# A change to a kernel

A Trainium2 kernel in raw Bass. Each change is traced through the code before it is run; then its result is given, and at the end why.

## The kernel

This version passes the check below. Parts that the changes do not touch are left out, as marked.

~~~python
from contextlib import ExitStack
import concourse.bass as bass
from concourse import mybir
F32 = mybir.dt.float32
F32R = mybir.dt.float32r
I32 = mybir.dt.int32
ALU = mybir.AluOpType
ACT = mybir.ActivationFunctionType
AX_X = mybir.AxisListType.X
P = 128
BANK = 512
EPS = 1e-5
DMA_INC = 16
HALF_LOWEST = -3.0e38
PAD_FROM = 96
STRIP = 32
class Shapes:
    def __init__(self, x_tiles, ctx_t, w_proj, w_out, mask):
# ... lines 19 to 23 left out
        self.batches, self.keys = mask.shape
# ... lines 25 to 27 left out
        self.row = self.heads * self.keys
        self.half = self.row // 2
# ... lines 30 to 32 left out
        self.kept_half = self.kept_row // 2
        self.slot = self.keys + self.keys % 2
        self.main = P // self.batches
        self.rest = self.keys - self.main
        self.rest_toks = self.batches * self.rest
        self.rest_rows = self.heads * self.rest
        self.key_t = -(-self.row // P)
        self.per_batch = self.tiles // self.batches
        assert self.toks == self.batches * self.keys and self.half <= BANK and self.heads % 2 == 0
        assert 2 * self.toks <= BANK and self.model <= BANK and self.dim_t == self.model_t == 4
        assert 0 < self.rest_toks <= STRIP and self.rest_rows <= P and self.heads * self.main == (self.key_t - 1) * P
        assert self.batches == 2 and self.kept % 2 == 0 and self.heads // 2 * self.slot <= BANK
def build(nc, x_tiles, x_rows, ctx_t, wk, wq_t, wv, wo, mask, gamma, beta, out, turned):
# ... lines 46 to 52 stand in the diff
    FREE_VW = 3
    FULL_PROJ, FULL_OUT = 3, 2
    RESTS_OF_VECTOR = (USES - 1,)
    STRIPS = P // STRIP
    NPAIRS = T // 2
    A11, A12, A22, S1, S2, S3, S4 = range(7)
# ... lines 59 to 61 left out
    KT = s.model_t // 2
    T_ORDER = (T1, T3, T2, T4)
# ... lines 64 to 67 left out
    with ExitStack() as stack:
        def sb(name, shape, dt=F32):
            return stack.enter_context(nc.sbuf_tensor(name, shape, dt))
        def sem(name):
            return stack.enter_context(nc.semaphore(name))
# ... lines 73 to 87 left out
        with ExitStack() as late:
            def lt(name, shape, dt=F32):
                return late.enter_context(nc.sbuf_tensor(name, shape, dt))
            xo_lo0 = lt("xo_lo0", [P, 7, KT, P], F32R)
            x_sum = lt("x_sum", [P, 4, KT, P])
            xo_hi0 = lt("xo_hi0", [P, 7, KT, P], F32R)
            xo_lo1 = lt("xo_lo1", [P, 7, KT, P], F32R)
# ... lines 95 to 101 stand in the diff
        with ExitStack() as raw:
            w_proj_sb = [raw.enter_context(nc.sbuf_tensor(f"w_proj{n}", [P, s.dim_t, s.ctx_t, P], F32))
                         for n in range(W_RING)]
# ... lines 105 to 116 left out
        def vw_and_proj(name, n):
            with ExitStack() as early:
                early.enter_context(nc.sbuf_tensor(f"vw_first{n}", [P, FREE_VW, s.batches, s.model], F32R))
                w_proj_hi.append(early.enter_context(nc.sbuf_tensor(f"w_proj_hi{n}", [P, s.dim_t, s.ctx_t, P], F32R)))
            with ExitStack() as early:
                early.enter_context(nc.sbuf_tensor(f"vw_taken{n}", [P, FREE_VW, s.batches, s.model], F32R))
# ... lines 123 to 130 left out
        with ExitStack() as spare:
            first_keys = spare.enter_context(nc.sbuf_tensor("first_keys", [P, s.dim_t, s.toks], F32))
# ... lines 133 to 137 left out
        t_hi1 = sb("t_hi1", [P, 3, KT, s.kept_half], F32R)
        sb("gap13", [P, 3 * KT * (s.half - s.kept_half)])
        t_hi, t_lo = [t_hi0, t_hi1], [t_lo0, t_lo1]
# ... lines 141 to 148 stand in the diff
        inv_sums = sb("inv_sums", [P, H])
        stats = sb("stats", [P, 15])
        mean_var = [sb(f"mean_var{n}", [P, 2]) for n in range(2)]
        rstd0 = sb("rstd0", [P, 1])
        with ExitStack() as early:
            def et(name, shape, dt=F32):
                return early.enter_context(nc.sbuf_tensor(name, shape, dt))
# ... lines 156 to 158 left out
            wo_lo_late = et("wo_lo_late", [P, s.model_t, s.dim_t, P], F32R)
            v_rest = [et(f"v_rest{n}", [P, s.dim_t, STRIP]) for n in range(2)]
            ctx_turned = et("ctx_turned", [P, s.ctx_t, s.toks])
# ... lines 162 to 170 stand in the diff
        kv_full = [prob1[:, 0:s.kept_row].rearrange("p (m k) -> p m k", m=s.dim_t),
# ... lines 172 to 178 stand in the diff
        pairs = [stack.enter_context(nc.psum_tensor(f"pair{n}", [P, 2, 512], F32)) for n in range(4)]
        ps_scores = pairs[1::-1]
        bank_a = ps_scores[0][:, 0, :]
        ps_pt = pairs[2]
        pt_blocks = ps_pt[:, :, :].rearrange("p a n -> p (a n)")[:, 0:s.key_t * P]\
# ... lines 184 to 187 left out
        HALF_HEADS = s.heads // 2
        slots = [pair[:, :, 0:HALF_HEADS * s.slot].rearrange("p a (h k) -> p a h k", k=s.slot) for pair in ps_scores]
        (scores_a, scores_e), (kept_a, kept_e) = [[slots[0][:, n, :, 0:keys] for n in range(2)] for keys in (s.keys, s.kept)]
# ... lines 191 to 209 left out
        pe_pt, pe_out = sem("pe_pt"), sem("pe_out")
# ... lines 211 to 214 left out
        act_exp, act_pt_hi = sem("act_exp"), sem("act_pt_hi")
# ... lines 216 to 218 left out
        act_exp_a, act_seed, act_x_in = sem("act_exp_a"), sem("act_seed"), sem("act_x_in")
        dve_mask, dve_ctx_lo, dve_o_lo = sem("dve_mask"), sem("dve_ctx_lo"), sem("dve_o_lo")
        dve_kv_lo, dve_rest = sem("dve_kv_lo"), sem("dve_rest")
        dve_a_lo, dve_vw_lo = sem("dve_a_lo"), sem("dve_vw_lo")
        dve_max, dve_inv, dve_prob = sem("dve_max"), sem("dve_inv"), sem("dve_prob")
        dve_pt_lo, dve_resid, dve_stats, dve_mv = sem("dve_pt_lo"), sem("dve_resid"), sem("dve_stats"), sem("dve_mv")
        pool_eps, dve_t, dve_t_lo = sem("pool_eps"), sem("dve_t"), sem("dve_t_lo")
        dve_comb, dve_half_max = sem("dve_comb"), sem("dve_half_max")
        dve_rel, dve_first_keys, act_last_key = sem("dve_rel"), sem("dve_first_keys"), sem("act_last_key")
        dve_centred, dve_last = sem("dve_centred"), sem("dve_last")
        pool_const, pool_p_lo = sem("pool_const"), sem("pool_p_lo")
        pool_rstd, pool_out = sem("pool_rstd"), sem("pool_out")
        pool_sum, pool_xo_lo = sem("pool_sum"), sem("pool_xo_lo")
# ... lines 232 to 238 stand in the diff
        def apart(p):
            return p < APART
# ... lines 241 to 244 left out
        def keys_put(p):
            return 3 if apart(p) else 4 if batch_of(p) == 0 else 6
# ... lines 247 to 274 left out
        def head_cols(t, half, h):
            rows = t[:, 2 * half:2 * half + 2, :, h * s.kept:(h + 1) * s.kept]
            apart = s.kept_row + (place(h, 1) - h) * s.kept
# ... lines 278 to 282 left out
        def block_of(chunk, tile, half):
            cols = slice(half * KT * P, (half + 1) * KT * P)
            return xt_in[chunk % XT_RING][:, tile, cols].rearrange("p (k q) -> p k q", q=P)
# ... lines 286 to 309 left out
        def mains_of(t):
            return t.rearrange("p (j k) -> p j k", k=2 * s.keys)[:, :, s.rest:s.rest + P]
# ... lines 312 to 327 left out
        def xo_lo_done(p, n):
            return SPLITS * p + n
# ... lines 330 to 352 left out
        def steps_of(n):
            at = T_ORDER.index(n)
# ... lines 355 to 358 left out
        def x_first(i):
            return FIRST_ON_X <= i <= T - 4 and i % 2 == 0
        def x_ahead(i):
            return sum(x_first(j) for j in range(i))
# ... lines 363 to 371 stand in the diff
            return 2 * p // s.per_batch
        def new_batch(p):
            return 2 * p % s.per_batch == 0
# ... lines 375 to 377 left out
        def _(sp):
            xt_v = x_tiles.rearrange("t p k q -> p t (k q)")
            x_v = x_rows.rearrange("(t p) n -> p t n", p=P)
            def load_xt(c):
                if c < XT_RING:
                    sp.wait_ge(dve_first_keys, 2)
# ... lines 384 to 395 left out
            def load_w_proj(u):
                src = (wk, wv)[u // H][u % H]
# ... lines 398 to 407 left out
            def load_w_out(u):
                src = (wq_t, wo)[u // H][u % H]
                if u >= W_RING:
                    sp.wait_ge(pe_outp, 2 * (u - W_RING + 1))
                if u == 0:
                    for half in range(2):
                        sp.dma_start(half_cols(w_out_sb[0], half), half_cols(src, half)).then_inc(ld_third[half], DMA_INC)
                else:
                    sp.dma_start(w_out_sb[u % W_RING][:, :, :, :], src).then_inc(ld_w_out[u % W_RING], DMA_INC)
            def store(t):
                sp.wait_ge(pool_out, t + 1)
                if t == LAST - 1:
                    sp.wait_ge(dve_last, 1)
# ... lines 421 to 440 stand in the diff
                sp.dma_start(rest_rows[place(h, 0) * rest_of:(place(h, 0) + 1) * rest_of, :, :],
                             strip_sb[0:rest_of, :, :]).then_inc(ld_rest, DMA_INC)
                for n in range(2):
                    b = 1 - n
                    to = place(h + n, b) * rest_of
                    sp.dma_start(rest_rows[to:to + rest_of, b, :], strip_sb[rest_of:2 * rest_of, n, :])\
                      .then_inc(ld_rest, DMA_INC)
            sp.dma_start(ctx_sb[:, :, :], ctx_t).then_inc(ld_ctx, DMA_INC)
            load_w_proj(0)
            for u in range(USES):
# ... lines 451 to 457 left out
                if u == H:
                    sp.dma_start(gamma_sb[:, :], gamma.partition_broadcast(P)).then_inc(ld_gamma, DMA_INC)
                    sp.dma_start(beta_sb[:, :], beta.partition_broadcast(P)).then_inc(ld_beta, DMA_INC)
# ... lines 461 to 464 left out
            sp.wait_ge(pe_outp, 2 * USES)
# ... lines 466 to 468 left out
                load_xt(c)
            for p in range(2, NPAIRS):
# ... lines 471 to 482 stand in the diff
                    sp.wait_ge(dve_last, 2)
                    sp.dma_start(out[t * P:(t + 1) * P, 0:COLS], out_sb[t % OUT_RING][:, 0:COLS])\
                      .then_inc(stored[t % OUT_RING], DMA_INC)
                else:
                    store(t)
            for n in range(OUT_RING):
                sp.wait_ge(stored[n], DMA_INC * len(range(n, T, OUT_RING)))
            sp.wait_ge(stored_last, DMA_INC)
        @block.tensor
        def _(pe):
            def open_gaps_of_e():
                pe.wait_ge(dve_prob, T - 1)
# ... lines 495 to 621 left out
            def first_product(p):
# ... lines 623 to 625 left out
                pe.wait_ge(pool_xo_lo, xo_lo_done(p, 1))
                product(p, kept_a, A11, right(a_hi, b, 0, 0), right(a_lo, b, 0, 0), False)
# ... lines 628 to 634 stand in the diff
                    pe.wait_ge(dve_comb, sums_before(p))
                product(p, kept_b, S2, t_at(t_hi, a_hi, T2, b), t_at(t_lo, a_lo, T2, b), apart(p))
            def product_s1(p):
# ... lines 638 to 644 stand in the diff
            def first_products(p):
                first_product(p)
                if apart(p):
# ... lines 648 to 654 left out
                pe.wait_ge(act_a11, p + 1)
                product(p, kept_a, A12, right(a_hi, b, 1, 0), right(a_lo, b, 1, 0), False)
# ... lines 657 to 663 stand in the diff
                product_s4(p)
                product_on_b(p)
            def product_s4(p):
                b = batch_of(p)
                pe.wait_ge(dve_comb, sums_before(p) + (2 if apart(p) else 1))
                product(p, kept_d if apart(p) else kept_e, S4, right(a_hi, b, 1, 1), right(a_lo, b, 1, 1), apart(p))
            def product_on_b(p):
                b = batch_of(p)
                pe.wait_ge(pool_xo_lo, xo_lo_done(p, 4))
                pe.wait_ge(dve_comb, sums_before(p) + (3 if apart(p) else 2))
                product(p, kept_b, A22, t_at(t_hi, a_hi, T4, b), t_at(t_lo, a_lo, T4, b), False)
# ... lines 675 to 681 stand in the diff
                for j in range(s.key_t - 1):
                    pe.transpose(ps_pt[:, j // 4, (j % 4) * P:(j % 4 + 1) * P], mains_of(prob[i % 2][:, :])[:, j, :],
# ... lines 684 to 687 left out
                mm.then_inc(pe_pt, 1)
            def rows_of(j):
                return P if j < s.key_t - 1 else s.rest_rows
            def out_rows(i):
                b = i // s.per_batch
                on_x = x_first(i)
                pe.wait_ge(dve_pt_lo, i + 1)
# ... lines 695 to 757 left out
            for p in range(2, NPAIRS):
# ... lines 759 to 765 left out
                    last_products(p)
                else:
# ... lines 768 to 774 stand in the diff
                    transpose_prob(a - 1)
                out_rows(a - 2)
# ... lines 777 to 783 left out
        def _(act):
            for w, ld, to in ((wk[0], ld_first, w_proj_sb[0]), (wk[1], ld_second, w_proj_sb[1])):
                for m in range(0, s.dim_t, 2):
                    act.dma_start(tile_cols(to, m), tile_cols(w, m)).then_inc(ld[m], DMA_INC)
# ... lines 788 to 805 left out
            def round_kv(u):
                if u >= 2:
                    act.wait_ge(pe_outp, 2 * (u - 1))
                to = first_keys if u == 0 else kv_full[u] if whole_out(u) else kv_split(u)
# ... lines 810 to 838 left out
            def split_rest(b):
                if b == 0:
                    act.wait_ge(ld_rest, strips_moved(H // 2))
                    act.wait_ge(dve_t_lo, len(T_PARTS))
                act.activation(vw_hi[0:s.rest_rows, s.key_t - 1, b, :], rest_rows[0:s.rest_rows, b, :], ACT.Copy)\
                   .then_inc(act_vw_hi, 1)
            def last_keys(p):
                act.wait_ge(dve_mask, 1)
                at = batch_of(p) * s.keys + s.kept
# ... lines 848 to 859 left out
                for heads in places:
                    over = low if len(heads.shape) == 2 else low.unsqueeze(1)
                    act.activation(heads, over.to_broadcast(list(heads.shape)), ACT.Copy, scale=2.0)\
                       .then_inc(act_last_key, 1)
            def seed(p):
                if p == 0:
                    act.wait_ge(dve_t, s.batches * T_STEPS[T4])
                    act.wait_ge(dve_t_lo, t_no[T2, s.batches - 1])
                    act.wait_ge(dve_mask, 1)
                else:
                    act.wait_ge(act_exp_a, p)
                b = batch_of(p)
# ... lines 872 to 893 stand in the diff
            def exps_second(p):
                i = 2 * p + 1
                act.wait_ge(dve_max, i + 1)
                for h in range(H):
                    cols = slice(h * s.keys, (h + 1) * s.keys)
                    src = c2[:, cols] if apart(p) else scores_bd[:, h // HALF_HEADS, h % HALF_HEADS, :]
                    e = act.activation(prob[i % 2][:, cols], src, ACT.Exp,
                                       bias=neg_max[i % 2][:, h:h + 1], accum_out=sums[i % 2][:, h:h + 1])
                e.then_inc(act_exp, 1)
            def round_t(n, b):
                act.wait_ge(dve_t, t_done(n, b))
                act.activation(t_at(t_hi, a_hi, n, b), t_sum(n, b), ACT.Copy).then_inc(act_t_hi, 1)
            def round_blocks(p):
# ... lines 907 to 921 left out
            def round_first_sums(p):
                act.wait_ge(pool_sum, 4 * p + 2)
                act.activation(xo_hi[p % 2][:, S1:S2 + 1, :, :], x_sum[:, 0:2, :, :], ACT.Copy).then_inc(act_xo_hi, 1)
            def round_later_sums(p):
                act.wait_ge(pool_sum, 4 * p + 4)
                act.activation(xo_hi[p % 2][:, S3:S4 + 1, :, :], x_sum[:, 2:4, :, :], ACT.Copy).then_inc(act_xo_hi, 1)
            def copy_a11(p):
                act.wait_ge(pe_prod, PRODUCTS * p + 1)
                if p > APART:
                    act.wait_ge(act_exp, 2 * p)
                elif p == APART:
                    act.wait_ge(dve_comb, sums_before(p))
                elif p > 0:
                    act.wait_ge(dve_comb, sums_before(p - 1) + 1)
                act.activation(kept_heads(s1[:, :]) if apart(p) else kept_b, kept_a, ACT.Copy).then_inc(act_a11, 1)
            def copy_s1(p):
                act.wait_ge(pe_prod, s1_done(p))
# ... lines 939 to 955 stand in the diff
                act.wait_ge(pool_rstd, i + 1)
                act.wait_ge(dve_centred, i + 1)
                act.activation(c, c, ACT.Copy, scale=rstd[i % 2][:, 0:1]).then_inc(act_scaled, 1)
            def scale_first_half(i):
# ... lines 960 to 962 left out
                act.activation(c, c, ACT.Copy, scale=rstd[i % 2][:, 0:1]).then_inc(act_scaled, 1)
            def put_x(i):
                c = i // CHUNK
                act.wait_ge(ld_x[c % X_RING], use(c, X_RING))
                act.wait_ge(dve_centred, i - 1)
                act.activation(ps_out[:, i % 2, 0:s.model], x_in[c % X_RING][:, i % CHUNK, :], ACT.Copy).then_inc(act_x_in, 1)
# ... lines 969 to 1025 left out
            exps_first(1)
            split_rest(1)
            last_keys(2)
# ... lines 1029 to 1069 stand in the diff
            split_pt(T - 1)
            scale(T - 3)
            scale_first_half(T - 2)
            act.wait_ge(dve_last, 3)
            act.dma_start(out[LAST * P:T * P, COLS:s.model], out_sb[LAST % OUT_RING][:, COLS:s.model])\
               .then_inc(stored_last, DMA_INC)
        @block.vector
        def _(dve):
            def relate_ctx():
                dve.wait_ge(ld_ctx, DMA_INC)
                for b in range(s.batches):
                    keys = ctx_sb[:, :, b * s.keys:(b + 1) * s.keys]
# ... lines 1082 to 1089 left out
            def relate_first_keys():
                for half in range(2):
                    tiles = slice(2 * half, 2 * half + 2)
                    keys = by_batch(first_keys[:, tiles, :])
# ... lines 1094 to 1101 left out
            def split_w_out(u, halves=range(2)):
                to = w_out_lo[u % W_RING] if u < H else values_lo(u)
# ... lines 1104 to 1167 left out
            def combine_first(p):
                if apart(p):
                    add_u2(p)
                add_w2(p)
# ... lines 1172 to 1186 left out
            def combine_c22(p):
                dve.wait_ge(pe_prod, s3_done(p))
                if apart(p):
                    dve.wait_ge(dve_comb, sums_before(p) + 2)
                if p > 0:
                    dve.wait_ge(act_exp, 2 * p)
                if apart(p):
                    dve.tensor_tensor(kept_of(c2[:, s.half:s.row]), kept_b, kept_heads(w2), ALU.add).then_inc(dve_comb, 1)
                else:
                    dve.tensor_tensor(kept_d, kept_b, kept_heads(s1[:, :]), ALU.add).then_inc(dve_comb, 1)
# ... lines 1197 to 1200 left out
            def max_c11(p):
                a = 2 * p
                dve.wait_ge(pe_prod, c11_done(p))
                if p > 0:
                    dve.wait_ge(act_exp, a - 1)
                max_of(neg_max[a % 2][:, 0:HALF_HEADS], scores_a).then_inc(dve_half_max, 1)
            def combine_c12(p):
                if apart(p):
                    add_c12(p)
                max_c12(p)
# ... lines 1211 to 1223 left out
            def combine_c21(p):
                if apart(p):
                    add_c21(p)
                max_c2(p)
# ... lines 1228 to 1230 left out
            def max_c2(p):
                a = 2 * p
                to = neg_max[(a + 1) % 2][:, :]
# ... lines 1234 to 1239 left out
                dve.wait_ge(act_last_key, keys_put(p))
                if apart(p):
                    max_of(to, by_keys(c2[:, :])).then_inc(dve_max, 1)
                else:
                    max_of(to.rearrange("p (a h) -> p a h", a=2), scores_bd).then_inc(dve_max, 1)
            def normalise(i):
                inv = beyond_e if inverse_on_e(i) else beyond_d
                dve.wait_ge(act_exp, i + 1)
                if i > 0:
                    dve.wait_ge(dve_prob, i)
                dve.reciprocal(inv, sums[i % 2][:, :]).then_inc(dve_inv, 1)
                dve.wait_ge(dve_inv, i + 1)
                scales = inv.rearrange("p (j n) -> p j n", n=2).unsqueeze(3)
                if i >= 2 and by_transfer(i - 2):
                    dve.wait_ge(dve_turn, turn_no(i - 2) + 1)
                elif i >= 2:
                    dve.wait_ge(pe_pt, pt_no(i - 2) + 1)
                dve.tensor_tensor(prob_rest[i % 2][:, 0:s.rest_rows].rearrange("p (j n k) -> p j n k", n=2, k=s.rest),
                                  ends_of(prob[i % 2][:, :], H // 2), scales.to_broadcast([P, H // 2, 2, s.rest]), ALU.mult)
                mains = mains_of(prob[i % 2][:, :]).rearrange("p j (n k) -> p j n k", n=2)
                dve.tensor_tensor(mains, mains, scales.to_broadcast([P, H // 2, 2, s.main]), ALU.mult)\
# ... lines 1261 to 1277 stand in the diff
                c = i // CHUNK
                dve.wait_ge(pe_out, i + 1)
                dve.wait_ge(ld_x[c % X_RING], use(c, X_RING))
                dve.wait_ge(dve_centred, i)
                y = ps_out[:, i % 2, 0:s.model]
                dve.tensor_tensor(y, ps_out[:, i % 2, 0:s.model], x_in[c % X_RING][:, i % CHUNK, :], ALU.add)\
                   .then_inc(dve_resid, 1)
# ... lines 1285 to 1287 left out
            def moments(i):
                y = ps_out[:, i % 2, 0:s.model]
                if x_first(i):
                    dve.wait_ge(pe_out, i + 1)
                    dve.wait_ge(dve_centred, i)
                else:
                    dve.wait_ge(dve_resid, x_behind(i + 1))
                if i == 0:
                    dve.wait_ge(pool_eps, 1)
                dve.bn_stats(stats[:, 6:12], y).then_inc(dve_stats, 1)
                dve.wait_ge(dve_stats, i + 1)
                aggregate(i, stats[:, 6:15])
# ... lines 1300 to 1303 left out
            def centre(i, y):
                mv = mean_var[i % 2]
                dve.wait_ge(dve_mv, i + 1)
                if i == 0:
                    dve.wait_ge(ld_gamma, DMA_INC)
                    dve.wait_ge(pool_rest, s.batches)
                if i >= 2:
                    dve.wait_ge(pool_out, i - 1)
                dve.scalar_tensor_tensor(out=centred[i % 2][:, :], in0=y, scalar=mv[:, 0:1], in1=gamma_sb[:, :],
                                         op0=ALU.subtract, op1=ALU.mult).then_inc(dve_centred, 1)
# ... lines 1314 to 1390 left out
            combine_first(1)
            max_c11(1)
# ... lines 1393 to 1399 stand in the diff
            split_pt(1)
            residual(0)
            moments(0)
            odd_bank, even_bank = ps_out[:, 1, 0:s.model], ps_out[:, 0, 0:s.model]
            for p in range(2, NPAIRS):
                a = 2 * p
                if p == 2:
# ... lines 1407 to 1415 left out
                    residual(a - 3)
                    moments(a - 3)
# ... lines 1418 to 1452 stand in the diff
            residual(T - 2)
            layer_norm(T - 2)
# ... lines 1455 to 1461 left out
        def _(pool):
# ... lines 1463 to 1470 left out
            def inverse_deviation(i):
                pool.wait_ge(dve_mv, i + 1)
                if i >= 2:
                    pool.wait_ge(act_scaled, i - 1)
                pool.tensor_tensor(rstd[i % 2][:, :], mean_var[i % 2][:, 1:2], minus_half[:, :], ALU.pow).then_inc(pool_rstd, 1)
            def shift(i):
                pool.wait_ge(act_scaled, i + 1)
                if i >= OUT_RING:
                    pool.wait_ge(stored[i % OUT_RING], DMA_INC * (i // OUT_RING))
                pool.tensor_tensor(out_sb[i % OUT_RING][:, :], centred[i % 2][:, :], beta_sb[:, :], ALU.add)\
                    .then_inc(pool_out, 1)
# ... lines 1482 to 1489 left out
            def first_block_sum(p):
                c = p
                a21, a22 = block_of(c, 1, 0), block_of(c, 1, 1)
                pool.wait_ge(ld_xt[c % XT_RING], use(c, XT_RING))
                if p == 0:
                    pool.wait_ge(pe_proj, 2 * (USES - 2))
                else:
                    pool.wait_ge(act_xo_hi, SPLITS * p)
# ... lines 1498 to 1512 stand in the diff
                    pool.wait_ge(pe_prod, PRODUCTS * (p - 1))
                elif p == 1:
# ... lines 1515 to 1518 left out
                src = xt_in[c % XT_RING][:, 0, :].rearrange("p (b k q) -> p b k q", b=2, q=P) if count == 2 \
                    else block_of(c, 1, 1).unsqueeze(1)
                blocks = slice(block, block + count)
                pool.tensor_tensor(xo_lo[p % 2][:, blocks, :, :], src, xo_hi[p % 2][:, blocks, :, :].bitcast(F32),
                                   ALU.subtract).then_inc(pool_xo_lo, 1)
            def split_sums(p, block, rounded):
                pool.wait_ge(act_xo_hi, SPLITS * p + rounded)
                blocks, at = slice(block, block + 2), block - S1
                pool.tensor_tensor(xo_lo[p % 2][:, blocks, :, :], x_sum[:, at:at + 2, :, :],
                                   xo_hi[p % 2][:, blocks, :, :].bitcast(F32), ALU.subtract).then_inc(pool_xo_lo, 1)
            def split_rest(b):
                pool.wait_ge(act_vw_hi, 2 * H + b + 1)
                pool.tensor_tensor(vw_lo[0:s.rest_rows, s.key_t - 1, b, :], rest_rows[0:s.rest_rows, b, :],
                                   vw_hi[0:s.rest_rows, s.key_t - 1, b, :].bitcast(F32), ALU.subtract)\
                    .then_inc(pool_rest, 1)
# ... lines 1534 to 1568 left out
            split_sums(0, S3, 4)
            split_block(0, A22, 1, 2)
# ... lines 1571 to 1594 stand in the diff
                    shift(i)
                elif i < LAST:
                    shift_first_half(i)
def kernel(x, ctx_768, mask_BxS2_if1, L0_xattn_Wq, L0_xattn_Wk, L0_xattn_Wv, L0_xattn_Wo, L0_xattn_gamma,
# ... lines 1599 to 1603 left out
    _, keys, ctx_width = ctx_768.shape
# ... lines 1605 to 1628 left out
    arrays = {name: np.ascontiguousarray(a) for name, a in arrays.items()}
    nc = bacc.Bacc("TRN2", target_bir_lowering=False, num_devices=1, dynamic_dma_scratch_size=1024)
# ... lines 1631 to 1637 stand in the diff
~~~

## The check

Each version is built for the chip and then run in the instruction-level simulator with its race detector on. The run must end, and the outputs must be finite and agree with the reference within bounds. A version can fail by a data race, a semaphore race, a deadlock, NaN or inf, wrong values, a read of memory that it has not written, or a refusal by the build. The simulator fills memory that was never written with NaN and refuses most reads of bytes that still belong to an earlier tile.

## Change 1, to the kernel above

~~~diff
--- before.py
+++ after.py
@@ -46,7 +46,8 @@
     s = Shapes(x_tiles, ctx_t, wk, wo, mask)
     T, H, USES = s.tiles, s.heads, 2 * s.heads
     W_RING, XT_RING, X_RING, OUT_RING = 3, 2, 3, 3
-    FIRST_TURNED, FIRST_ON_X = 3, 2
+    FIRST_TURNED, FIRST_ON_X = (6, 3), 2
+    EVEN_BY_TRANSFER = 4
     CHUNK = 2
     CHUNKS = T // CHUNK
     WARM_UP = 8
@@ -95,7 +96,7 @@
             lt("gap0", [P, 256])
             xo_hi1 = lt("xo_hi1", [P, 7, KT, P], F32R)
             lt("gap1", [P, 256])
-            blocks_t = lt("blocks_t", [P, STRIPS, s.key_t, STRIP])
+            blocks_odd = lt("blocks_odd", [P, STRIPS, s.key_t, STRIP])
             lt("gap3", [P, s.row + P - s.key_t * P])
             x_in = [lt(f"x_in{n}", [P, CHUNK, s.model]) for n in range(X_RING)]
             xo_hi, xo_lo = [xo_hi0, xo_hi1], [xo_lo0, xo_lo1]
@@ -141,8 +142,8 @@
         with ExitStack() as early:
             strip_sb = early.enter_context(nc.sbuf_tensor("strip_sb", [P, 2, s.model], F32))
         c12 = sb("c12", [P, s.half])
-        prob_rest = [sb("prob_rest0", [P, s.rest_rows]), sb("prob_rest1", [P, P])]
-        sb("gap2", [P, 288 - s.rest_rows - P])
+        prob_rest = [sb(f"prob_rest{n}", [P, P]) for n in range(2)]
+        sb("gap2", [P, 288 - 2 * P])
         prob1 = sb("prob1", [P, s.row])
         neg_max = [sb(f"neg_max{n}", [P, H]) for n in range(2)]
         sums = [sb(f"sums{n}", [P, H]) for n in range(2)]
@@ -162,9 +163,11 @@
             rest_rows = et("rest_rows", [P, s.batches, s.model])
             wo_lo_even = et("wo_lo_even", [P, s.model_t, s.dim_t, P], F32R)
             assert s.dim_t * s.model_t * P <= 2 * s.batches * s.model
-        c2 = sb("c2", [P, s.row])
-        u2_w2 = sb("u2_w2", [P, 2, s.kept_half])
-        sb("gap14", [P, 2 * (s.half - s.kept_half)])
+        with ExitStack() as early:
+            c2 = early.enter_context(nc.sbuf_tensor("c2", [P, s.row], F32))
+            u2_w2 = early.enter_context(nc.sbuf_tensor("u2_w2", [P, 2, s.kept_half], F32))
+        blocks_t = [sb("blocks_even", [P, STRIPS, s.key_t, STRIP]), blocks_odd]
+        prob_t_even = sb("prob_t_even", [P, STRIPS, s.key_t, STRIP])
         u2, w2 = u2_w2[:, 0, :], u2_w2[:, 1, :]
         prob = [sb("prob0", [P, s.row]), prob1]
         assert s.dim_t * s.kept_toks == s.kept_row
@@ -172,7 +175,7 @@
                    second_keys[:, :].rearrange("p (m k) -> p m k", m=s.dim_t)]
         pt_hi = [sb(f"pt_hi{n}", [P, s.key_t, P], F32R) for n in range(2)]
         pt_lo = [sb(f"pt_lo{n}", [P, s.key_t, P], F32R) for n in range(2)]
-        prob_t = sb("prob_t", [P, STRIPS, s.key_t, STRIP])
+        prob_t = [prob_t_even, sb("prob_t_odd", [P, STRIPS, s.key_t, STRIP])]
         centred = [sb(f"centred{n}", [P, s.model]) for n in range(2)]
         out_sb = [sb(f"out_sb{n}", [P, s.model]) for n in range(OUT_RING)]
         rstd = [rstd0, sb("rstd1", [P, 1])]
@@ -232,7 +235,8 @@
         pool_o_lo, pool_v_rest, pool_turned = sem("pool_o_lo"), sem("pool_v_rest"), sem("pool_turned")
         pool_rest = sem("pool_rest")
         dve_zero, dve_turn, act_turn = sem("dve_zero"), sem("dve_turn"), sem("act_turn")
-        kept_turn, ld_turn = sem("kept_turn"), sem("ld_turn")
+        kept_turn = [sem(f"kept_turn{n}") for n in range(2)]
+        ld_turn = [sem(f"ld_turn{n}") for n in range(2)]
         LAST = T - 1
         COLS = s.model // 2
         last_ae = ps_scores[0][:, :, 0:COLS]
@@ -363,9 +367,23 @@
         def x_behind(i):
             return i - x_ahead(i)
         def by_transfer(i):
-            return i % 2 == 1 and FIRST_TURNED <= i <= T - 4
+            return FIRST_TURNED[i % 2] <= i <= T - 4
         def turn_no(i):
-            return (i - FIRST_TURNED) // 2
+            return sum(by_transfer(j) for j in range(i))
+        def same_side_no(i):
+            return (i - FIRST_TURNED[i % 2]) // 2
+        def out_of_banks(i):
+            return by_transfer(i) and i % 2 == 1
+        def taken_no(i):
+            return sum(by_transfer(j) and not out_of_banks(j) for j in range(i))
+        def by_strips(t):
+            return t[:, :, :].rearrange("p t (a q) -> p t a q", q=STRIP)
+        def landed(i):
+            return prob_t[i % 2][:, :, :, :].rearrange("p a t q -> p t a q")
+        def bank_free(i):
+            return i - 1 if out_of_banks(i - 1) else i
+        def a22_early(p):
+            return p >= EVEN_BY_TRANSFER
         def pt_no(i):
             return sum(not by_transfer(j) for j in range(i))
         def batch_of(p):
@@ -421,20 +439,25 @@
                 sp.dma_start(out[t * P:(t + 1) * P, :], out_sb[t % OUT_RING][:, :])\
                   .then_inc(stored[t % OUT_RING], DMA_INC)
             def keep_blocks(i):
+                side = i % 2
                 sp.wait_ge(dve_turn, turn_no(i) + 1)
-                if i > FIRST_TURNED:
-                    sp.wait_ge(ld_turn, STRIPS * DMA_INC * turn_no(i))
-                sp.dma_start(turned.rearrange("g a j f -> (a j) g f"),
-                             blocks_t[:, :, :, :].rearrange("p g t q -> p g (t q)")).then_inc(kept_turn, DMA_INC)
+                if i > FIRST_TURNED[side]:
+                    sp.wait_ge(ld_turn[side], STRIPS * DMA_INC * same_side_no(i))
+                sp.dma_start(turned[side].rearrange("g a j f -> (a j) g f"),
+                             blocks_t[side][:, :, :, :].rearrange("p g t q -> p g (t q)"))\
+                  .then_inc(kept_turn[side], DMA_INC)
             def load_turned(i):
-                sp.wait_ge(kept_turn, DMA_INC * (turn_no(i) + 1))
-                if i == FIRST_TURNED:
+                side = i % 2
+                sp.wait_ge(kept_turn[side], DMA_INC * (same_side_no(i) + 1))
+                if i == FIRST_TURNED[side]:
                     sp.wait_ge(pool_rest, s.batches)
-                else:
-                    sp.wait_ge(act_turn, turn_no(i))
+                elif out_of_banks(i):
+                    sp.wait_ge(dve_pt_lo, i - 1)
+                else:
+                    sp.wait_ge(act_turn, taken_no(i - 2) + 1)
                 for g in range(STRIPS):
-                    sp.dma_start(prob_t[g * STRIP:(g + 1) * STRIP, :, :, :].rearrange("p a t q -> p a (t q)"),
-                                 turned[g].rearrange("a j f -> j a f")).then_inc(ld_turn, DMA_INC)
+                    sp.dma_start(prob_t[side][g * STRIP:(g + 1) * STRIP, :, :, :].rearrange("p a t q -> p a (t q)"),
+                                 turned[side, g].rearrange("a j f -> j a f")).then_inc(ld_turn[side], DMA_INC)
             def move_strips(pair):
                 h, rest_of = 2 * pair, s.rest
                 sp.wait_ge(act_strip, pair + 1)
@@ -471,12 +494,14 @@
                 a = 2 * p
                 if p + 2 < CHUNKS:
                     load_xt(p + 2)
-                if by_transfer(a - 1):
-                    keep_blocks(a - 1)
-                    load_turned(a - 1)
+                moved = [i for i in (a - 1, a) if by_transfer(i)]
+                for i in moved:
+                    keep_blocks(i)
+                for i in moved:
+                    load_turned(i)
+                store(a - 4)
                 if X_RING <= p + 1 < CHUNKS:
                     load_x(p + 1)
-                store(a - 4)
                 store(a - 3)
             for t in range(T - 4, T):
                 if t == LAST:
@@ -628,7 +653,7 @@
             def product_s2(p):
                 b = batch_of(p)
                 pe.wait_ge(act_xo_hi, SPLITS * p + 3)
-                pe.wait_ge(pool_xo_lo, xo_lo_done(p, 2))
+                pe.wait_ge(pool_xo_lo, xo_lo_done(p, 3 if a22_early(p) else 2))
                 if not apart(p):
                     pe.wait_ge(act_a11, p + 1)
                 elif p > 0:
@@ -638,7 +663,7 @@
                 b = batch_of(p)
                 if not apart(p):
                     pe.wait_ge(act_xo_hi, SPLITS * p + 3)
-                    pe.wait_ge(pool_xo_lo, xo_lo_done(p, 2))
+                    pe.wait_ge(pool_xo_lo, xo_lo_done(p, 3 if a22_early(p) else 2))
                     pe.wait_ge(dve_prob, 2 * p - 1)
                     pe.wait_ge(act_last_key, keys_put(p))
                 product(p, kept_d if apart(p) else kept_e, S1, t_at(t_hi, a_hi, T1, b), t_at(t_lo, a_lo, T1, b))
@@ -657,7 +682,7 @@
             def product_s3(p):
                 b = batch_of(p)
                 pe.wait_ge(act_xo_hi, SPLITS * p + 4)
-                pe.wait_ge(pool_xo_lo, xo_lo_done(p, 3))
+                pe.wait_ge(pool_xo_lo, xo_lo_done(p, 4 if a22_early(p) else 3))
                 pe.wait_ge(dve_comb, sums_before(p) + 1)
                 product(p, kept_b, S3, t_at(t_hi, a_hi, T3, b), t_at(t_lo, a_lo, T3, b), apart(p))
             def last_products(p):
@@ -675,7 +700,7 @@
             def transpose_prob(i):
                 pe.wait_ge(dve_prob, i + 1)
                 if i >= 1:
-                    pe.wait_ge(dve_pt_lo, i)
+                    pe.wait_ge(dve_pt_lo, bank_free(i))
                 else:
                     pe.wait_ge(dve_vw_lo, 2 * H)
                     pe.wait_ge(act_strip, H // 2)
@@ -768,7 +793,8 @@
                     product_on_a(p)
                     product_s3(p)
                     product_s4(p)
-                    transpose_prob(a - 2)
+                    if not by_transfer(a - 2):
+                        transpose_prob(a - 2)
                     product_on_b(p)
                     out_rows(a - 3)
                 if p == NPAIRS - 1:
@@ -872,22 +898,28 @@
                 low = mask_low[:, b * s.keys:(b + 1) * s.keys].unsqueeze(1).to_broadcast([P, HALF_HEADS, s.keys])
                 act.activation(scores_a, low, ACT.Copy, scale=2.0).then_inc(act_seed, 1)
             def exps_first(p):
+                exps_of_a(p)
+                if p + 1 < NPAIRS:
+                    seed(p + 1)
+                if p == 0:
+                    last_keys(0)
+                    round_later_sums(1)
+                elif p == 2:
+                    round_later_sums(p + 1)
+                exps_of_e(p)
+            def exps_of_a(p):
                 i = 2 * p
                 act.wait_ge(dve_half_max, p + 1)
-                for h in range(H):
-                    if h == H // 2:
-                        e.then_inc(act_exp_a, 1)
-                        if p + 1 < NPAIRS:
-                            seed(p + 1)
-                        if p == 0:
-                            last_keys(0)
-                            round_later_sums(1)
-                        elif 2 <= p < NPAIRS - 1:
-                            round_later_sums(p + 1)
-                        act.wait_ge(dve_max, i + 1)
+                for h in range(HALF_HEADS):
+                    e = act.activation(prob[i % 2][:, h * s.keys:(h + 1) * s.keys], scores_a[:, h, :], ACT.Exp,
+                                       bias=neg_max[i % 2][:, h:h + 1], accum_out=sums[i % 2][:, h:h + 1])
+                e.then_inc(act_exp_a, 1)
+            def exps_of_e(p):
+                i = 2 * p
+                act.wait_ge(dve_max, i + 1)
+                for h in range(HALF_HEADS, H):
                     at = h % HALF_HEADS * s.keys
-                    src = scores_a[:, h, :] if h < HALF_HEADS else c12[:, at:at + s.keys] if apart(p) \
-                        else scores_e[:, h - HALF_HEADS, :]
+                    src = c12[:, at:at + s.keys] if apart(p) else scores_e[:, h - HALF_HEADS, :]
                     e = act.activation(prob[i % 2][:, h * s.keys:(h + 1) * s.keys], src, ACT.Exp,
                                        bias=neg_max[i % 2][:, h:h + 1], accum_out=sums[i % 2][:, h:h + 1])
                 e.then_inc(act_exp, 1)
@@ -939,17 +971,21 @@
                 act.wait_ge(dve_comb, sums_before(p))
                 act.activation(kept_heads(s1[:, :]), kept_e, ACT.Copy).then_inc(act_s1, 1)
             def take_turned(i):
-                act.wait_ge(ld_turn, STRIPS * DMA_INC * (turn_no(i) + 1))
-                act.wait_ge(dve_pt_lo, i)
-                src = prob_t[:, :, :, :].rearrange("p a t q -> p t a q")
-                act.activation(pt_blocks.rearrange("p t (a q) -> p t a q", q=STRIP), src, ACT.Copy).then_inc(act_turn, 1)
+                act.wait_ge(ld_turn[i % 2], STRIPS * DMA_INC * (same_side_no(i) + 1))
+                act.wait_ge(dve_pt_lo, bank_free(i))
+                act.activation(pt_blocks.rearrange("p t (a q) -> p t a q", q=STRIP), landed(i), ACT.Copy)\
+                   .then_inc(act_turn, 1)
             def split_pt(i):
-                if by_transfer(i):
-                    act.wait_ge(act_turn, turn_no(i) + 1)
-                else:
-                    act.wait_ge(pe_pt, pt_no(i) + 1)
                 if i >= 2:
                     act.wait_ge(pe_out, i - 1)
+                if out_of_banks(i):
+                    act.wait_ge(ld_turn[i % 2], STRIPS * DMA_INC * (same_side_no(i) + 1))
+                    act.activation(by_strips(pt_hi[i % 2]), landed(i), ACT.Copy).then_inc(act_pt_hi, 1)
+                    return
+                if by_transfer(i):
+                    act.wait_ge(act_turn, taken_no(i) + 1)
+                else:
+                    act.wait_ge(pe_pt, pt_no(i) + 1)
                 act.activation(pt_hi[i % 2][:, :, :], pt_blocks, ACT.Copy).then_inc(act_pt_hi, 1)
             def scale(i):
                 c = centred[i % 2][:, :]
@@ -1029,41 +1065,42 @@
             copy_a11(2)
             split_pt(1)
             exps_second(1)
-            for p in range(2, NPAIRS):
+            copy_s1(2)
+            split_pt(2)
+            put_x(2)
+            round_blocks(3)
+            scale(0)
+            round_first_sums(3)
+            exps_first(2)
+            exps_second(2)
+            for p in range(3, NPAIRS):
                 a = 2 * p
-                if p > 2:
-                    copy_a11(p)
+                copy_a11(p)
                 copy_s1(p)
-                if p > 2:
+                if p == 3:
                     scale(a - 5)
-                if by_transfer(a - 3):
-                    take_turned(a - 3)
-                    split_pt(a - 3)
-                if p == 2:
-                    split_pt(a - 2)
-                    put_x(a - 2)
                 if p + 1 < NPAIRS:
                     round_blocks(p + 1)
+                split_pt(a - 3)
                 if p == 3:
+                    split_pt(a - 2)
+                put_x(a - 2)
+                exps_of_a(p)
+                if by_transfer(a - 2):
+                    take_turned(a - 2)
+                    split_pt(a - 2)
+                exps_of_e(p)
+                scale(a - 4)
+                if p + 1 < NPAIRS:
                     round_first_sums(p + 1)
-                    split_pt(a - 2)
-                    scale(a - 4)
-                    put_x(a - 2)
-                else:
-                    scale(a - 4)
-                    if p + 1 < NPAIRS:
-                        round_first_sums(p + 1)
-                if p > 3:
-                    put_x(a - 2)
-                    split_pt(a - 2)
-                exps_first(p)
-                if p == NPAIRS - 1:
+                    seed(p + 1)
+                    round_later_sums(p + 1)
+                else:
                     split_pt(a - 1)
                 exps_second(p)
-                if p > 2 and p + 1 == NPAIRS:
-                    scale(a - 3)
                 if p + 1 < NPAIRS and new_batch(p + 1):
                     last_keys(p + 1)
+                scale(a - 3)
             split_pt(T - 2)
             last_x()
             scale(T - 4)
@@ -1261,17 +1298,21 @@
                    .then_inc(dve_prob, 1)
             def turn_blocks(i):
                 dve.wait_ge(dve_prob, i + 1)
-                if i == FIRST_TURNED:
-                    dve.wait_ge(dve_zero, 1)
-                else:
-                    dve.wait_ge(kept_turn, DMA_INC * turn_no(i))
-                to = blocks_t[:, :, :, :].rearrange("p g t q -> p t g q")
-                main = mains_of(prob[1][:, :]).rearrange("p t (g k) -> p t g k", k=STRIP)
+                if i == FIRST_TURNED[i % 2]:
+                    dve.wait_ge(dve_zero, 2)
+                else:
+                    dve.wait_ge(kept_turn[i % 2], DMA_INC * same_side_no(i))
+                to = blocks_t[i % 2][:, :, :, :].rearrange("p g t q -> p t g q")
+                main = mains_of(prob[i % 2][:, :]).rearrange("p t (g k) -> p t g k", k=STRIP)
                 dve.transpose(to[:, 0:s.key_t - 1, :, :], main)
-                dve.transpose(to[:, s.key_t - 1, :, :], prob_rest[1][:, :].rearrange("p (g k) -> p g k", k=STRIP))\
+                dve.transpose(to[:, s.key_t - 1, :, :], prob_rest[i % 2][:, :].rearrange("p (g k) -> p g k", k=STRIP))\
                    .then_inc(dve_turn, 1)
             def split_pt(i):
                 dve.wait_ge(act_pt_hi, i + 1)
+                if out_of_banks(i):
+                    dve.tensor_tensor(by_strips(pt_lo[i % 2]), landed(i), by_strips(pt_hi[i % 2]).bitcast(F32),
+                                      ALU.subtract).then_inc(dve_pt_lo, 1)
+                    return
                 dve.tensor_tensor(pt_lo[i % 2][:, :, :], pt_blocks, pt_hi[i % 2][:, :, :].bitcast(F32),
                                   ALU.subtract).then_inc(dve_pt_lo, 1)
             def residual(i):
@@ -1393,7 +1434,8 @@
             combine_c22(1)
             split_pt(0)
             normalise(1)
-            dve.memset(prob_rest[1][:, s.rest_rows:P], 0.0).then_inc(dve_zero, 1)
+            for n in range(2):
+                dve.memset(prob_rest[n][:, s.rest_rows:P], 0.0).then_inc(dve_zero, 1)
             combine_c12(1)
             combine_c21(1)
             normalise(2)
@@ -1418,35 +1460,48 @@
                     centre(a - 3, odd_bank)
                     normalise(a)
                     continue
+                if p == 3:
+                    combine_first(p)
+                    moments(a - 4)
+                    split_pt(a - 3)
+                    max_c11(p)
+                    combine_c22(p)
+                    centre(a - 4, even_bank)
+                    normalise(a - 1)
+                    turn_blocks(a - 1)
+                    split_pt(a - 2)
+                    combine_c12(p)
+                    combine_c21(p)
+                    normalise(a)
+                    turn_blocks(a)
+                    residual(a - 3)
+                    moments(a - 3)
+                    centre(a - 3, odd_bank)
+                    continue
+                moments(a - 4)
+                normalise(a - 1)
                 combine_first(p)
-                if p == 3:
-                    moments(a - 4)
-                split_pt(a - 3)
+                centre(a - 4, even_bank)
                 max_c11(p)
                 combine_c22(p)
-                if p == 3:
-                    centre(a - 4, even_bank)
-                normalise(a - 1)
+                split_pt(a - 3)
+                combine_c12(p)
                 if by_transfer(a - 1):
                     turn_blocks(a - 1)
+                combine_c21(p)
                 split_pt(a - 2)
-                combine_c12(p)
-                combine_c21(p)
-                if p == NPAIRS - 1:
-                    normalise(a)
+                normalise(a)
+                if by_transfer(a):
+                    turn_blocks(a)
                 residual(a - 3)
                 if p == NPAIRS - 1:
                     split_pt(a - 1)
                 moments(a - 3)
                 centre(a - 3, odd_bank)
-                if p == NPAIRS - 1:
-                    normalise(a + 1)
-                    moments(a - 2)
-                    split_pt(a)
-                else:
-                    normalise(a)
-                    moments(a - 2)
-                centre(a - 2, even_bank)
+            normalise(T - 1)
+            moments(T - 4)
+            split_pt(T - 2)
+            centre(T - 4, even_bank)
             residual(T - 3)
             layer_norm(T - 3)
             split_pt(T - 1)
@@ -1498,15 +1553,16 @@
                     pool.wait_ge(pool_xo_lo, xo_lo_done(p, 0))
                 pool.tensor_tensor(x_sum[:, 0, :, :], a21, a22, ALU.add).then_inc(pool_sum, 1)
             def later_block_sums(p):
-                c = p
-                a11, a12 = block_of(c, 0, 0), block_of(c, 0, 1)
-                a21 = block_of(c, 1, 0)
-                sum1, sum2, sum3, sum4 = [x_sum[:, n, :, :] for n in range(4)]
+                second_block_sum(p)
+                last_block_sums(p)
+            def second_block_sum(p):
                 pool.wait_ge(pool_sum, 4 * p + 1)
-                pool.tensor_tensor(sum2, sum1, a11, ALU.subtract).then_inc(pool_sum, 1)
-                pool.tensor_tensor(sum3, a11, a21, ALU.subtract).then_inc(pool_sum, 1)
+                pool.tensor_tensor(x_sum[:, 1, :, :], x_sum[:, 0, :, :], block_of(p, 0, 0), ALU.subtract).then_inc(pool_sum, 1)
+            def last_block_sums(p):
+                a11, a12, a21 = block_of(p, 0, 0), block_of(p, 0, 1), block_of(p, 1, 0)
+                pool.tensor_tensor(x_sum[:, 2, :, :], a11, a21, ALU.subtract).then_inc(pool_sum, 1)
                 pool.wait_ge(pool_sum, 4 * p + 2)
-                pool.tensor_tensor(sum4, a12, sum2, ALU.subtract).then_inc(pool_sum, 1)
+                pool.tensor_tensor(x_sum[:, 3, :, :], a12, x_sum[:, 1, :, :], ALU.subtract).then_inc(pool_sum, 1)
             def split_block(p, block, count, rounded):
                 c = p
                 if p >= 2:
@@ -1571,24 +1627,38 @@
             pool.wait_ge(ld_beta, DMA_INC)
             for p in range(NPAIRS):
                 a = 2 * p
-                if a >= 4:
-                    inverse_deviation(a - 4)
-                if p + 1 < NPAIRS:
+                if p + 1 < EVEN_BY_TRANSFER:
+                    if a >= 4:
+                        inverse_deviation(a - 4)
                     block_sums(p + 1)
                     if p == 1:
                         split_rest(0)
                     split_block(p + 1, A11, 2, 1)
                     split_sums(p + 1, S1, 3)
                     split_sums(p + 1, S3, 4)
-                if a >= 4:
-                    shift(a - 4)
-                    inverse_deviation(a - 3)
+                    if a >= 4:
+                        shift(a - 4)
+                        inverse_deviation(a - 3)
+                    split_block(p + 1, A22, 1, 2)
+                    if p == 1:
+                        split_rest(1)
+                    if a >= 4:
+                        shift(a - 3)
+                    continue
                 if p + 1 < NPAIRS:
+                    split_block(p + 1, A11, 2, 1)
+                    first_block_sum(p + 1)
+                    second_block_sum(p + 1)
                     split_block(p + 1, A22, 1, 2)
-                if p == 1:
-                    split_rest(1)
-                if a >= 4:
-                    shift(a - 3)
+                inverse_deviation(a - 4)
+                if p + 1 < NPAIRS:
+                    last_block_sums(p + 1)
+                    split_sums(p + 1, S1, 3)
+                shift(a - 4)
+                inverse_deviation(a - 3)
+                if p + 1 < NPAIRS:
+                    split_sums(p + 1, S3, 4)
+                shift(a - 3)
             for i in range(T - 4, T):
                 inverse_deviation(i)
                 if i < LAST - 1:
@@ -1631,7 +1701,7 @@
     aps = {n: nc.dram_tensor(n, a.shape, mybir.dt.from_np(a.dtype), kind="ExternalInput").ap()
            for n, a in arrays.items()}
     out = nc.dram_tensor("out", (batches * queries, model), F32, kind="ExternalOutput").ap()
-    turned = nc.dram_tensor("turned", (4, 4, 32, 160), F32, kind="Internal").ap()
+    turned = nc.dram_tensor("turned", (2, 4, 4, 32, 160), F32, kind="Internal").ap()
     build(nc, out=out, turned=turned, **aps)
     result = run_bass_kernel_spmd(nc, [arrays], core_ids=[0])
     return result.results[0]["out"].reshape(batches, queries, model)
~~~

### Trace

1. Hunks in order.
- Constants: `FIRST_TURNED = (6, 3)`, `EVEN_BY_TRANSFER = 4`.
- SBUF: `blocks_t` becomes `blocks_odd`; `prob_rest` is two [P,128] tiles; `gap2` shrinks; `c2` and `u2_w2` become early aliases of `blocks_even` and `prob_t_even`; `prob_t` is a pair.
- Semaphores: `kept_turn`, `ld_turn` per side.
- Helpers: `turn_no`, `same_side_no`, `taken_no`, `bank_free`, `out_of_banks`.
- SP: two keeps, then two loads; `store(a - 4)` moves before `load_x`.
- PE: `xo_lo` counts; `bank_free`; no transpose of transferred even tiles.
- ACT: `exps_first` split; odd tiles go from `prob_t` straight to `pt_hi`; loop reordered.
- DVE: two memsets, both sides turned, `normalise(a - 1)` moved earlier.
- Pool: A22 split becomes second for p>=4; shifts interleaved.
- DRAM `turned` gains a side dimension.

2. Sizes. `turned` (4,4,32,160) gives `key_t` = 5; `heads * main` = 4*128 with main = 64 gives 8 heads. Both layouts from `prob_rest` through `gap2` total 288 words. The new block tiles are 640 words each, 1280 together, against 2*row = 16*keys for the old group. With rest <= 16, 77 keys would give 1232, a growth of 48 words or 192 bytes. The full total cannot be formed. Everything from `prob0` on shifts slightly over `wo_lo_late`, `rest_rows` and `wo_lo_even`. Their exact offsets depend on omitted lines 156 to 158. `centre(0)` and the first odd `load_turned` wait for `pool_rest`; whether `pt_lo` now meets another early tile is not shown.

3. Does `blocks_even` overwrite a live `c2`? Its first write is `turn_blocks(6)` at p=3. `exps_second(1)` is the last `c2` reader if APART is 2, and `normalise(3)` waits for `act_exp` 4 before that write. `prob_t_even` is loaded only after `kept_turn[0]`, which follows `dve_turn`. The alias is ordered.

4. Are the padding columns written? `prob_rest[n][:, s.rest_rows:P]` is memset for both n, and `dve.wait_ge(dve_zero, 2)` waits for both. Normalisation writes the other columns. Transposes of `prob[0]` read main columns written by the exps and scaled by `normalise`.

5. Transfer counts. Turns run 3,5,6,7,8...; `turn_no` gives 0,1,2,3,4. `keep_blocks(5)` waits for `ld_turn[1]` 64, `keep_blocks(7)` for 128. `turn_blocks(7)` waits for `kept_turn[1]` 32. Each wait for a load asks for all four DMA increments, 64 per tile, matching the full-completion rule of the Trainium skill's "DMA: Bandwidth & Descriptors". No partial count is used.

6. Reuse of `prob_t`. `load_turned(5)` waits for `dve_pt_lo` 4, thus after `split_pt(3)` on DVE, itself after ACT's read. `load_turned(8)` waits for `act_turn` 1, which is `take_turned(6)`. Later tiles add one per even tile. The slots close. `blocks_t` is protected by `kept_turn` on the same side.

7. PSUM transpose pair. `transpose_prob(4)` waits for `dve_pt_lo` 3, since tile 3 never enters the pair. `take_turned(6)` waits for 5, covering tile 4. At the tail, `transpose_prob(T-3)` waits for T-3, covering in-bank tile T-4. `pe_pt` counts 0,1,2,4,T-3,T-2,T-1, as `pt_no` does. No early overwrite appears.

8. Reuse of `prob`. `exps_of_a(4)` writes `prob0` after `dve_half_max` 5; `max_c11(4)` follows `turn_blocks(6)` on DVE. `exps_second(4)` writes `prob1` after `dve_max` 10, and `combine_c21(4)` follows `turn_blocks(7)`. `normalise(8)` waits for turn 6 before changing `prob_rest[0]`.

9. Pool order. At p=3 chunk 4 splits A11, A22, S1/S2, S3/S4. PE now waits 3 for S1/S2 and 4 for S3/S4; A11 waits 1 and the final A22 waits 4. `x_sum[3]` waits for `pool_sum` 4p+2, which includes its input `x_sum[1]`. `first_block_sum` still waits for the previous ACT rounding before replacing `x_sum`. These closed.

10. Possible cycle at p=3: ACT needs `split_pt(4)` before `put_x(4)`. PE transposes 4 after S3/S4; DVE supplies `combine_c22(3)` and then `centre(2)`, without needing `put_x(4)`. ACT then scales 2 after Pool's `inverse_deviation(2)`; only after that does Pool need `round_first_sums(4)`. No circle.

11. Middle trip p=4. DVE takes `moments(4)`, `normalise(7)`, `combine_first(4)`, `centre(4)`. ACT's `split_pt(5)` needs the odd load; `take_turned(6)` needs `dve_pt_lo` 5, satisfied since p=3. DVE's `split_pt(6)` then proceeds after `combine_c21(4)`. SP's `keep_blocks(8)` waits for `normalise(8)`, but Pool's `shift(5)` needs only `store(2)`, already issued at p=3. Pool's `shift(7)` one trip later needs `store(4)`. Progress continues.

12. Tail. ACT splits T-5, T-4, T-3, then T-2 and T-1; DVE follows that order. Scaling runs T-6, T-5, T-4, T-3. DVE normalises T-1 before `moments(T-4)`; PE's `out_rows(T-4)` requires `dve_pt_lo` T-3 and ACT's `put_x(T-4)`. No missing split or scale. The unrolled p=2 drops the conditional `last_keys(3)`; that matters only if `new_batch(3)`, with per_batch dividing 6. T is not shown.

13. Can moved `normalise(a - 1)` collide in a score bank? Its inverse lies in `beyond_e` or `beyond_d`. In steady trips S1 and S4 use e, and `product_s1` waits only for the even normalisation, suggesting odd inverses use d. The selector is omitted. ACT has finished reading d by `act_exp` 2p. At a new batch, however, `last_keys(p + 1)` writes score-bank places immediately after `exps_second(p)`, while DVE may start this normalisation. `moments(a - 4)` comes first and waits for `pe_out`. If PE's omitted lines place `out_rows(a - 4)` after S1, S1's `act_last_key` wait closes it; otherwise the Trainium skill's PSUM page makes same-bank, same-quadrant access a collision. Lines 759 to 765 decide and are left out.

14. New operands: `landed(i)` and `by_strips` are three free dimensions in SBUF, on ACT and DVE. Both DVE inputs start at partition zero. No PSUM access is given to Pool or DMA.

15. Printed lines show no certain failure. The riskiest new access is `take_turned(6)` overwriting the PSUM pair, closed by `act.wait_ge(dve_pt_lo, bank_free(i))`. Residual risks are the early normalisation at a batch change and the shifted SBUF aliases. The forecast is a pass, with a data race the leading alternative.

Verdict before the run: it passes the check (chance of passing: 64 in 100).

### Result

The version failed with a data race.

~~~text
PsumBankConflict: PSUM bank conflict (core 0): DVE WRITE(pair0) and the earlier Activation WRITE(pair0) both use PSUM bank 1, partitions 0-31, and nothing orders them: the earlier instruction is Activation instruction #361 and engine DVE is only synchronized with Activation instructions through #359.
Prior Instruction I-3663 : ACT Activation out=[dt.float32@pair0_set+76:[[1024, 128], [512, 2], [78, 4]]] in=[dt.float32@mask_low_set+153:[[154, 128], [0, 2], [0, 4]], 0, 2, 0] func=ActivationFunctionType.Copy  update:S[act_last_key]++1
Current Instruction I-4821 : DVE Reciprocal wait:S[dve_prob]>=15 out=[dt.float32@pair0_set+824:[[1024, 128], [1, 8]]] in=[dt.float32@sums1_set:[[8, 128], [1, 8]]]  update:S[dve_inv]++1
~~~

## Trying a fix

Step 13 found it: `last_keys(8)` is Activation #361, writing banks 0 and 1 of `pair0`; the moved `normalise(15)`, waiting for `dve_prob` 15, writes `pair0` at 824, in bank 1. Its `act_exp` wait reaches likely only #359. A wait for `act_last_key` must precede it.

~~~diff
--- before.py
+++ after.py
@@ -1480,4 +1480,6 @@
                     continue
                 moments(a - 4)
+                if new_batch(p):
+                    dve.wait_ge(act_last_key, keys_put(p))
                 normalise(a - 1)
                 combine_first(p)
~~~

At p=8 `keys_put(8)` is 6, the count that `max_c2(8)` already awaits, so both late key writes precede the reciprocal. ACT issues them straight after `exps_second(7)`. A left-out wait in `last_keys` likely asks only for `normalise(14)`, so no circle should arise. No count or space changes. The main risk is another conflict later in the run, at the batch change or the tail, hidden by this stop. Chance of passing: 80 in 100.

The patched version passed the check.

The run confirms that the wait before `normalise(a - 1)` closes the reported conflict and that the stop had hidden no other that the check sees; the patched version was not run on a chip. It cures the fault. Only the overlap of `last_keys(8)` with that normalisation at the batch change is given up; the early `normalise(a - 1)` stays. The forecast's "likely" guesses at a left-out wait in `last_keys`; the run met no deadlock there.

## Why change 1 failed

Two engines that touch one PSUM bank in the same quadrant must be ordered, even at disjoint columns. The rule comes from the message and the Trainium skill's "PSUM — Partial Sum Buffer".

Before the change, `combine_c22(p)` stood in front of the normalisation. Its `s3_done` wait follows `product_s1`, which holds `pe.wait_ge(act_last_key, keys_put(p))`. That chain ordered DVE behind ACT. `split_pt(a - 3)` stood in front of the normalisation too, and its `act_pt_hi` wait at pair 8 counts an Activation that ACT issued after `last_keys(8)`.

That page measured ScalarE and VectorE overlaps raising error 1004 and mostly dropping the colliding writes. A chip would be harmed whenever the two overlap in time; not run.

The trace in hindsight. Step 13 reached the right pair but left it open: "If PE's omitted lines place `out_rows(a - 4)` after S1, S1's `act_last_key` wait closes it". It called the left-out lines decisive, yet the printed end of the PE loop settles it. Every trip issues `out_rows(a - 2)`, outside both the `else` branch and the `if p == NPAIRS - 1`. Tile 12 is therefore `a - 2` of trip 7, before the S1 product of trip 8, and `moments(12)` waiting for `pe_out` 13 gives no order with `last_keys(8)`.

The removed order was printed as well: `combine_c22(p)` before `normalise(a - 1)`. Step 13 never asked which wait that order had supplied. Step 15 then ranked the open race as residual and forecast a pass. Step 12's worry about `new_batch(3)` is empty: the message places batch 1's key writes just before the normalisation of tile 15, so the batch changes at pair 8 and `per_batch` is 16, which does not divide 6.

To carry over. When a PSUM read or write is moved earlier on one engine, list the waits it used to stand behind and check that the remaining ones still cover the other engines' rare accesses to the same bank and quadrant, here ACT's mask writes at a batch change. To see whether a semaphore implies that order, find the loop trip in which the awaited tile is actually issued.
